# A change to a kernel

A Trainium2 kernel in raw Bass. Each change is traced through the code before it is run; then its result is given, and at the end why.

## The inputs

From the reference program:

~~~python
kernel_name = 'mk_lm_tower_d1_tok_ids4096_r4_dd9431'
~~~

The reference program's inputs, by name, type and shape:

~~~text
x: int32 [2, 2048]
L0_tok_W: float32 [1024, 4100]
L0_tok_b: float32 [1024]
L0_attn_w_qkv: float32 [1536, 1024]
L0_attn_b_qkv: float32 [1536]
L0_attn_w_o: float32 [1024, 1024]
L0_attn_b_o: float32 [1024]
L0_ffn_W_base: float32 [1024, 1024]
L0_ffn_b_base: float32 [1024]
L0_ffn_enc0: float32 [32, 1024]
L0_ffn_enc1: float32 [8, 1024]
L0_ffn_coefs0: float32 [3, 1024, 32]
L0_ffn_coefs1: float32 [3, 1024, 8]
L0_ffn_mask0: bool [3, 1024, 32]
L0_ffn_mask1: bool [3, 1024, 8]
~~~

## The kernel

This version passes the check below. Parts that the changes do not touch are left out, as marked.

~~~python
from contextlib import ExitStack
import numpy as np
import concourse.bass as bass
from concourse import mybir
P = 128
F32 = mybir.dt.float32
F32R = mybir.dt.float32r
BF16 = mybir.dt.bfloat16
I32 = mybir.dt.int32
U8 = mybir.dt.uint8
ALU = mybir.AluOpType
ACT = mybir.ActivationFunctionType
AX = mybir.AxisListType.X
BATCH, SEQ, D, VOCAB, ORDER = 2, 2048, 1024, 1024, 4
HEADS, KV_HEADS, HD = 32, 8, 32
GROUP = HEADS // KV_HEADS
Q_DIM, KV_DIM = HEADS * HD, KV_HEADS * HD
QKV_DIM = Q_DIM + 2 * KV_DIM
EPS = 1e-5
R0, R1, E = 32, 8, 3
R = R0 + R1
SBUF_BYTES = 212832
SCALING = 16.0 / 32.0
DC = D // P
TOKENS = BATCH * SEQ
CT = 512
CHUNKS = TOKENS // CT
TPC = CT // P
QK_TILES = (Q_DIM + KV_DIM) // P
Q_TILES = Q_DIM // P
TILES = TOKENS // P
W_SLOTS = 4
FOUR_EARLY = 2
WR_AT = (SBUF_BYTES - 4 * DC * R - 4 * 7 * P - 4 * 24 * D) // 4
NORM_BEHIND = 3
QT = SEQ // P
QC = SEQ // CT
ALL_HEADS = BATCH * HEADS
GROUPS = ALL_HEADS // GROUP
MASKED = -1e30
K_ROWS, M_ROW = 96, 96
class Steps:
    def __init__(self, eng, sem, base):
        self.eng, self.sem, self.at = eng, sem, base
    def do(self, ins):
        self.at = self.at + 1
        ins.then_inc(self.sem, 1)
        self.eng.wait_ge(self.sem, self.at)
def pass_waits(eng, passed):
    eng.sem_inc(passed, 1)
def stats_at(n):
    return (2, 4, 6, 8) if n == 0 else (0, 2, 4, 6)
def turns_at(n):
    return (6, 8) if n == 0 else (5, 7)
def load_queries(sp, hand, q_hi, q_lo, g, c):
    for r, q in enumerate((q_hi, q_hi, q_lo)):
        rows = q[g * P:(g + 1) * P, c * CT:(c + 1) * CT]
        sp.dma_start(hand.qs[c][r * HD:(r + 1) * HD].bitcast(F32), rows.rearrange("(h d) t -> d h t", d=HD)
                     ).then_inc(hand.q_loaded[c], 16)
def load_keys(sp, dst, strips, g, c, loaded):
    for r, k in enumerate(strips):
        sp.dma_start(dst[r * HD:(r + 1) * HD, c * CT:(c + 1) * CT].bitcast(F32),
                     k[g * HD:(g + 1) * HD, c * CT:(c + 1) * CT]).then_inc(loaded[c], 16)
class Handover:
    def __init__(self, nc, ctx):
        sb = lambda n, s, d: ctx.enter_context(nc.sbuf_tensor(n, s, d))
        sem = lambda n: ctx.enter_context(nc.semaphore(n))
        self.ident = sb("ident", [P, P], F32)
        with ExitStack() as of_b:
            held = lambda n, s, d: of_b.enter_context(nc.sbuf_tensor(n, s, d))
            self.consts_in, self.masks = held("consts_in", [P, 3, P], F32), held("masks", [P, 6, P], BF16)
        with ExitStack() as of_c:
            held = lambda n, s, d: of_c.enter_context(nc.sbuf_tensor(n, s, d))
# ... lines 74 to 77 left out
        with ExitStack() as of_a:
            held = lambda n, s, d: of_a.enter_context(nc.sbuf_tensor(n, s, d))
            self.hbuf = held("hbuf", [P, 2, TPC, D], F32)
        with ExitStack() as of_b:
            held = lambda n, s, d: of_b.enter_context(nc.sbuf_tensor(n, s, d))
            self.qs = [held(f"qs{c}", [P, GROUP, CT], F32R) for c in range(2)]
            self.k_max, self.k_score = held("k_max", [P, SEQ], F32R), held("k_score", [P, SEQ], F32R)
        with ExitStack() as of_prep:
            held = lambda n, s, d: of_prep.enter_context(nc.sbuf_tensor(n, s, d))
            held("below_prep", [P, 6 * D], F32)
            self.cf, self.mkf = held("cf", [P, DC, E, R], F32), held("mkf", [P, DC, E, R], F32)
        with ExitStack() as of_c:
            held = lambda n, s, d: of_c.enter_context(nc.sbuf_tensor(n, s, d))
# ... lines 91 to 94 left out
        with ExitStack() as early:
            held = lambda n, s, d: early.enter_context(nc.sbuf_tensor(n, s, d))
# ... lines 97 to 111 left out
def part_a(nc, hand, x_ctx, tables, tok_b, w_qkv_t, b_qk, b_v, rope, h_dram, q_hi, q_lo, k_hi, k_lo, v_dram, ident_in,
           mask_qk, mask_kq, coefs, mask, fourier_t):
    with ExitStack() as ctx:
        sb = lambda n, s, d: ctx.enter_context(nc.sbuf_tensor(n, s, d))
        sem = lambda n: ctx.enter_context(nc.semaphore(n))
# ... lines 117 to 141 left out
        tr_ps = ctx.enter_context(nc.psum_tensor("tr_ps", [P, 2, DC, P], F32))
        qk_ps = ctx.enter_context(nc.psum_tensor("qk_ps", [P, 2, CT], F32))
        v_ps = ctx.enter_context(nc.psum_tensor("v_ps", [P, 2, 512], F32))
# ... lines 145 to 162 left out
        LAST = CHUNKS - 1
# ... lines 164 to 175 left out
            def store_h(m, t):
                sp.wait_ge(h_ready, m * TPC + t + 1)
                sp.dma_start(h_dram[m * CT + t * P:m * CT + (t + 1) * P, :], hbuf[:, m % 2, t, :]
                             ).then_inc(h_stored[t], 16)
            def store_rotated(n, f):
                sp.wait_ge(rlo_done, n * QK_TILES + f + 1)
                b, cols = n // QC, slice((n % QC) * CT, (n % QC + 1) * CT)
                hi, lo, row = (q_hi, q_lo, b * Q_DIM + f * P) if f < Q_TILES else \
                    (k_hi, k_lo, b * KV_DIM + (f - Q_TILES) * P)
                for dst, src in ((hi, rot_hi), (lo, rot_lo)):
                    sp.dma_start(dst[row:row + P, cols], src[:, f % 2, :].bitcast(F32)).then_inc(rot_stored[f % 2], 16)
            def store_v(n, t):
                sp.wait_ge(v_done, n * TPC + t + 1)
                sp.dma_start(v_dram[n // QC, :, (n % QC) * TPC + t, :], vt[:, t, :]).then_inc(v_stored[t], 16)
# ... lines 190 to 226 left out
            def gather(m, t, k):
                if k == 0 and m == 1:
                    pool.wait_ge(w_lo_done, DC)
                if k == 0 and m >= 2:
                    pool.wait_ge(tr_ready, (m - 2) * TPC + t + 1)
                if m + k > 0:
                    pool.wait_ge(gathered[t], 16 * (m * ORDER + k))
                pass_waits(pool, pool_passed)
                j = t * ORDER + k
                nc.gpsimd.indirect_dma_start(
                    hbuf[:, m % 2, t, :], None, tables[k], bass.IndirectOffsetOnAxis(ap=idx[:, m, j:j + 1], axis=0),
                    compute_op=ALU.bypass if k == 0 else ALU.add).then_inc(gathered[t], 16)
# ... lines 239 to 256 left out
        def _(act):
# ... lines 258 to 261 left out
            def deviation(m, t):
                act.wait_ge(var_ready, m * TPC + t + 1)
                nc.scalar.activation(std[:], var[:], ACT.Sqrt).then_inc(std_ready, 1)
            def normalise(m, t):
                act.wait_ge(norm_ready, m * TPC + t + 1)
                act.wait_ge(h_stored[t], 16 * (m + 1))
                h = hbuf[:, m % 2, t, :]
                nc.scalar.activation(h, h, ACT.Identity, scale=rstd[:, t:t + 1], bias=shift[:, t:t + 1]
                                     ).then_inc(xn_ready, 1)
            def x_high(m, t):
                if m > 0 and t < 2:
                    act.wait_ge(qk_ready, m * QK_TILES)
                if m > 0 and t >= 2:
                    act.wait_ge(v_ready, (m - 1) * TPC + t + 1)
                act.wait_ge(tr_ready, m * TPC + t + 1)
                nc.scalar.copy(x_hi[:, :, t * P:(t + 1) * P], tr_ps[:, t % 2]).then_inc(x_hi_done, 1)
            def add_bias(n, f):
                at = n * QK_TILES + f
                act.wait_ge(qk_ready, at + 1)
                if at >= 2:
                    act.wait_ge(rot_done, at - 1)
                nc.scalar.activation(qf[:, f % 2, :], qk_ps[:, f % 2, :], ACT.Identity,
                                     bias=bqk[:, f:f + 1]).then_inc(qf_done, 1)
            def rot_high(n, f):
                at = n * QK_TILES + f
                act.wait_ge(rot_done, at + 1)
                if at >= 2:
                    act.wait_ge(rot_stored[f % 2], 32 * (at // 2))
                nc.scalar.copy(rot_hi[:, f % 2, :], qrot[:, f % 2, :]).then_inc(rhi_done, 1)
            for t in range(0, TPC, 2):
# ... lines 292 to 317 left out
        def _(dve):
# ... lines 319 to 323 left out
            LN_STEPS, ROT_STEPS = 4, 3
            def layer_norm(m, t):
# ... lines 326 to 328 left out
                dve.wait_ge(gathered[t], 16 * ORDER * (m + 1))
                nc.vector.tensor_tensor(h, h, tokb[:], ALU.add).then_inc(h_ready, 1)
                dve.wait_ge(h_ready, at + 1)
                step.do(nc.vector.bn_stats(stats[:, 0, :], h[:, 0:512]))
                step.do(nc.vector.bn_stats(stats[:, 1, :], h[:, 512:1024]))
                pass_waits(dve, dve_passed)
                step.do(nc.vector.bn_aggr(mv[:], stats[:].rearrange("p a s -> p (a s)")))
                nc.vector.tensor_scalar(var[:], mv[:, 1:2], EPS, None, ALU.add).then_inc(var_ready, 1)
                dve.wait_ge(std_ready, at + 1)
                if at >= TPC:
# ... lines 339 to 343 left out
            def x_low(m, t):
                dve.wait_ge(x_hi_done, m * TPC + t + 1)
                sl = slice(t * P, (t + 1) * P)
                nc.vector.tensor_tensor(x_lo[:, :, sl], tr_ps[:, t % 2], x_hi[:, :, sl].bitcast(F32),
                                        ALU.subtract).then_inc(x_lo_done, 1)
            swap = [i ^ 1 for i in range(32)]
            def rotate(n, f):
                at = n * QK_TILES + f
                step = Steps(dve, rot_step, at * ROT_STEPS)
                s = f % 2
                dve.wait_ge(qf_done, at + 1)
                if f == 0:
                    dve.wait_ge(tab_loaded, 16 * (n + 1))
                pass_waits(dve, dve_passed)
                step.do(nc.vector.stream_shuffle(qsw[:, s, :], qf[:, s, :], swap))
                step.do(nc.vector.tensor_tensor(qsw[:, s, :], qsw[:, s, :], tab[:, 1, :], ALU.mult))
                step.do(nc.vector.tensor_tensor(qrot[:, s, :], qf[:, s, :], tab[:, 0, :], ALU.mult))
                nc.vector.tensor_tensor(qrot[:, s, :], qrot[:, s, :], qsw[:, s, :], ALU.add).then_inc(rot_done, 1)
            def rot_low(n, f):
                dve.wait_ge(rhi_done, n * QK_TILES + f + 1)
                nc.vector.tensor_tensor(rot_lo[:, f % 2, :], qrot[:, f % 2, :], rot_hi[:, f % 2, :].bitcast(F32),
                                        ALU.subtract).then_inc(rlo_done, 1)
            def values(n, t):
                dve.wait_ge(v_ready, n * TPC + t + 1)
                if n > 0:
                    dve.wait_ge(v_stored[t], 16 * n)
                nc.vector.tensor_tensor(vt[:, t], v_ps[:, t % 2, 0:KV_DIM], bv[:], ALU.add).then_inc(v_done, 1)
            for t in range(0, TPC, 2):
                layer_norm(0, t)
# ... lines 373 to 395 left out
        def _(pe):
            pe.wait_ge(consts, 64)
            def transpose(m, t):
                at = m * TPC + t
                pe.wait_ge(xn_ready, at + 1)
                if at >= 2:
                    pe.wait_ge(x_lo_done, at - 1)
                for c in range(DC):
                    mm = nc.tensor.transpose(tr_ps[:, t % 2, c, :], hbuf[:, m % 2, t, c * P:(c + 1) * P],
                                             ident[:])
                mm.then_inc(tr_ready, 1)
            def queries_keys(n, f):
                at = n * QK_TILES + f
# ... lines 409 to 412 left out
                for c in range(DC):
                    w = (w_hi[:, c, f * P:(f + 1) * P], w_lo[:, c, f * P:(f + 1) * P])
                    x = (x_hi[:, c, :], x_lo[:, c, :])
                    for k, (a, b) in enumerate(((0, 0), (0, 1), (1, 0))):
                        mm = nc.tensor.matmul(qk_ps[:, f % 2, :], w[a], x[b], start=(c == 0 and k == 0),
                                              stop=(c == DC - 1 and k == 2))
                mm.then_inc(qk_ready, 1)
            def values(n, t):
                at = n * TPC + t
                pe.wait_ge(x_lo_done, at + 1)
                if at >= 2:
                    pe.wait_ge(v_done, at - 1)
                for c in range(DC):
                    w = (w_hi[:, c, Q_DIM + KV_DIM:], w_lo[:, c, Q_DIM + KV_DIM:])
                    x = (x_hi[:, c, t * P:(t + 1) * P], x_lo[:, c, t * P:(t + 1) * P])
                    for k, (a, b) in enumerate(((0, 0), (1, 0), (0, 1))):
                        mm = nc.tensor.matmul(v_ps[:, t % 2, 0:KV_DIM], x[b], w[a], start=(c == 0 and k == 0),
                                              stop=(c == DC - 1 and k == 2))
                mm.then_inc(v_ready, 1)
            transpose(0, 0)
            transpose(0, 1)
# ... lines 434 to 450 left out
def score_steps():
    return [(c, i) for c in range(QH) for i in [c] + list(range(c))]
def max_units():
    heads_of = lambda diagonal, t: GROUP // (t + 1) if diagonal and t < 2 else 1
    return [(c, kc, t, range(h, h + heads_of(kc == c, t))) for c in range(QC) for kc in range(c + 1)
            for t in range(TPC) for h in range(0, GROUP, heads_of(kc == c, t))]
def masked_late(unit):
    c, kc, t, heads = unit
    return kc == c and len(heads) == 1
QW = CT // 2
QH = SEQ // QW
STEPS, MAXES = score_steps(), max_units()
NS, NM = len(STEPS), len(MAXES)
FIRST_OF = [min(s for s, (c, _) in enumerate(STEPS) if c == k) for k in range(QH)]
LAST_OF = [max(s for s, (c, _) in enumerate(STEPS) if c == k) for k in range(QH)]
LAST_OF_ROWS = [LAST_OF[2 * k + 1] for k in range(QC)]
FIRST_OF_ROWS = [FIRST_OF[2 * k] for k in range(QC)]
K_LAST = [max(s for s, (_, i) in enumerate(STEPS) if i // 2 == k) for k in range(QC)]
K_FIRST = [min(s for s, (_, i) in enumerate(STEPS) if i // 2 == k) for k in range(QC)]
SLOTS, SUM_SLOTS = 8, 4
SCORE_SLOTS, MAX_BANKS = 2, 3
LAG = 3
def sum_sets():
    sets = []
    for c in range(QH):
        if c % 2 == 0:
            sets.append((FIRST_OF[c],))
        rest = range(FIRST_OF[c] + 1 - c % 2, LAST_OF[c] + 1)
        sets += [(k, k + 1) for k in rest[::2]]
    return sets
SETS = sum_sets()
SET_OF = [j for j, steps in enumerate(SETS) for s in steps]
DIRECT = [len(SETS) - k for k in (8, 6, 4, 2, 1)]
def unsummed(g, j):
    return g == GROUPS - 1 and j in DIRECT
def sums_made(g, j):
    return g * len(SETS) + sum(not unsummed(g, k) for k in range(j + 1))
LEAD, FIRST_LEAD = 18, 14
TURN_AFTER = 5
FOUR_AT, FOUR_EVERY, DELTA_AT, DELTA_EVERY = 8, 2, 50, 1
W_O_GROUP, DEN_GROUP, DEN_PARTS = 2, 11, 8
DEN_COLS = SEQ * HEADS // P // DEN_PARTS
W_IN, EARLY_W1 = 3, 3
def max_entries():
    ends = [max(n for n, u in enumerate(MAXES) if u[0] == c) for c in range(QC)]
    entries = []
    for n in range(NM):
        for c in range(QC - 1):
            if n == ends[c] + 1 + TURN_AFTER:
                entries.append((n * (NS - 1) // NM, "turn", c))
        entries.append((n * (NS - 1) // NM, "max", n))
    return entries + [(NS - 1, "turn", QC - 1)]
ENTRIES = max_entries()
NE = len(ENTRIES)
AT_STEP = [[n for n, e in enumerate(ENTRIES) if e[0] == k] for k in range(NS)]
TURN_OF = [[n for n, e in enumerate(ENTRIES) if e[1:] == ("turn", c)][0] for c in range(QC)]
K_MAX_LAST = [max(n for n, e in enumerate(ENTRIES) if e[1] == "max" and MAXES[e[2]][1] == k) for k in range(QC)]
LAST_MAX = [max(n for n, u in enumerate(MAXES) if u[0] == c) for c in range(QC)]
def entries_in(s, first, last):
    lead = lambda k: min(FIRST_LEAD + k + k // 3, k + LEAD) if first else k + LEAD
    return [(k // NS, n) for k in range(lead(s), lead(s + 1)) if k < NS or not last for n in AT_STEP[k % NS]]
def load_attended(sp, hand, o_dram, recip_dram, t):
    b, s, cols = t // QT, t % 2, slice((t % QT) * P, (t % QT + 1) * P)
    part = o_dram[b * Q_DIM:(b + 1) * Q_DIM, cols]
    sp.dma_start(hand.o_in[:, s, 0], part.rearrange("(c p) t -> p c t", p=P)).then_inc(hand.o_loaded[s], 16)
    by_head = recip_dram[b * HEADS:(b + 1) * HEADS, cols].rearrange("(c j) t -> j c t", j=P // HD)
    for j in range(P // HD):
        sp.dma_start(hand.o_in[j * HD:(j + 1) * HD, s, 1], by_head[j:j + 1].broadcast_to([HD, DC, P])
                     ).then_inc(hand.o_loaded[s], 16)
def part_b(nc, hand, w0_hi, w0_lo, q_hi, q_lo, k_hi, k_lo, v_dram, o_dram, den_dram, recip_dram, w_o_t, w_base_t,
           w1_dram, enc, fourier_t):
    with ExitStack() as ctx:
        sb = lambda n, s, d: ctx.enter_context(nc.sbuf_tensor(n, s, d))
        sem = lambda n: ctx.enter_context(nc.semaphore(n))
        hand.qs = hand.qs + [sb(f"qs{c}", [P, GROUP, CT], F32R) for c in range(2, QC)]
        qs, k_max, k_score, ident, masks = hand.qs, hand.k_max, hand.k_score, hand.ident, hand.masks
        vs = sb("vs", [P, QT, HD], F32)
        ones = sb("ones", [P, HD], F32)
        mpart = sb("mpart", [P, GROUP * TPC, QC], F32)
        mcol = sb("mcol", [P, GROUP * TPC], F32)
        m_hi = sb("m_hi", [GROUP * TPC, P], F32R)
        m_lo = sb("m_lo", [GROUP * TPC, P], F32R)
        w_raw = sb("w_raw", [P, D], F32)
        den = w_raw[:, 0:SEQ * HEADS // P]
        with ExitStack() as early:
            held = lambda n, rows, d: early.enter_context(nc.sbuf_tensor(n, [rows, D], d))
            enc_sb, tw = held("enc_sb", R, F32), held("tw", R, F32)
            enc_lo, tw_lo = held("enc_lo", R, F32R), held("tw_lo", R, F32R)
            enc3, tw3 = held("enc3", 3 * R, F32R), held("tw3", 3 * R, F32R)
        probs = sb("probs", [P, SLOTS, 2, GROUP, QW], F32)
        sums = sb("sums", [P, SUM_SLOTS, GROUP, QW], F32)
        od_sb = sb("od_sb", [P, 2, 2, QW], F32)
        ident_m, mqk = masks[:, 0, :], masks[:, 5, :]
        mkq = masks[:, 1:2, :].broadcast_to([P, 2, P])
        st_ps = ctx.enter_context(nc.psum_tensor("st_ps", [P, SCORE_SLOTS, GROUP, QW], F32))
        mx_ps = ctx.enter_context(nc.psum_tensor("mx_ps", [P, MAX_BANKS, CT], F32))
        od_ps = ctx.enter_context(nc.psum_tensor("od_ps", [P, 2, QW], F32))
        slot_ps = [st_ps[:, k].rearrange("p h q -> p (h q)") for k in range(SCORE_SLOTS)]
        q_loaded, k_max_loaded, stored, four_in = hand.q_loaded, hand.k_max_loaded, hand.stored, hand.four_in
        k_score_loaded = [sem(f"k_score_loaded{c}") for c in range(QC)]
        v_loaded = [sem(f"v_loaded{c}") for c in range(QC)]
        ones_done, k_ones_done = sem("ones_done"), sem("k_ones_done")
        enc_in, base_in = sem("enc_in"), [sem(f"base_in{c}") for c in range(DC)]
        enc_hi_done, enc_lo_done, enc_rows = sem("enc_hi_done"), sem("enc_lo_done"), sem("enc_rows")
        tw_ready, tw_done, tw_hi_done = sem("tw_ready"), sem("tw_done"), sem("tw_hi_done")
        tw_lo_done, tw_rows = sem("tw_lo_done"), sem("tw_rows")
        delta_ready, delta_taken = sem("delta_ready"), sem("delta_taken")
        w1_ready, w1_stored = sem("w1_ready"), sem("w1_stored")
        w_raw_in, w0_hi_done, w0_lo_done = sem("w_raw_in"), sem("w0_hi_done"), sem("w0_lo_done")
        den_loaded, den_inverted = sem("den_loaded"), sem("den_inverted")
        max_ready, max_done, max_all = sem("max_ready"), sem("max_done"), sem("max_all")
        m_hi_done, m_rows = sem("m_hi_done"), sem("m_rows")
        st_ready, exp_done = sem("st_ready"), sem("exp_done")
        sum_step, sum_done, batch_done = sem("sum_step"), sem("sum_done"), sem("batch_done")
        od_copied = sem("od_copied")
        LOAD, STORE = 3 * 16, 2 * 16
        block = ctx.enter_context(nc.Block())
        def groups(group):
            for g in range(GROUPS):
                group(g, g == 0, g == GROUPS - 1)
        @block.sync
        def _(sp):
            def load_q(g, c):
                load_queries(sp, hand, q_hi, q_lo, g, c)
            def load_k(dst, g, c, loaded):
                load_keys(sp, dst, (k_hi, k_lo, k_hi), g, c, loaded)
            def load_v(g, c):
                b, h = g // KV_HEADS, g % KV_HEADS
                sp.dma_start(vs[:, c * TPC:(c + 1) * TPC, :],
                             v_dram[b, :, c * TPC:(c + 1) * TPC, h * HD:(h + 1) * HD]).then_inc(v_loaded[c], 16)
            def store(g, c):
                sp.wait_ge(od_copied, g * QH + c + 1)
                sp.dma_start(o_dram[g * P:(g + 1) * P, c * QW:(c + 1) * QW], od_sb[:, c % 2, 0, :]
                             ).then_inc(stored[c % 2], 16)
                sp.dma_start(den_dram[g * GROUP:(g + 1) * GROUP, c * QW:(c + 1) * QW], od_sb[0:P:HD, c % 2, 1, :]
                             ).then_inc(stored[c % 2], 16)
            def send_rows(g, c):
                sp.wait_ge(m_hi_done, g * QC + c + 1)
                for r, m in enumerate((m_hi, m_lo)):
                    if r == 1:
                        sp.wait_ge(max_done, g * NE + TURN_OF[c] + 1)
                    sp.dma_start(qs[c][M_ROW + r:M_ROW + r + 1].bitcast(F32).rearrange("a h (t p) -> a (h t) p", p=P),
                                 m[:].bitcast(F32)).then_inc(m_rows, 16)
            def load_base(c):
                sp.dma_start(hand.base[:, c, :], w_base_t[c * P:(c + 1) * P, :]).then_inc(base_in[c], 16)
            def output_weight(g):
                c = g - W_O_GROUP
                if c == 0:
                    sp.wait_ge(w1_stored, 16 * DC)
                if 0 < c < DC:
                    sp.wait_ge(w0_lo_done, 2 * c)
                if 0 <= c < DC:
                    sp.dma_start(w_raw[:], w_o_t[c * P:(c + 1) * P, :]).then_inc(w_raw_in, 16)
            def first_reciprocals(g):
                parts = lambda a: a[0:HEADS].rearrange("h (a t) -> (h a) t", a=P // HEADS)
                if g == DEN_GROUP:
                    sp.wait_ge(w0_lo_done, 2 * DC)
                    for s in range(2):
                        sp.wait_ge(stored[s], STORE * (GROUPS // BATCH) * QH // 2)
                    sp.dma_start(den, parts(den_dram)).then_inc(den_loaded, 16)
                if g == DEN_GROUP + 2:
                    sp.wait_ge(den_inverted, DEN_PARTS)
                    sp.dma_start(parts(recip_dram), den).then_inc(hand.recip_stored, 16)
                if g == GROUPS - 1:
                    sp.wait_ge(hand.recip_stored, 16)
            def group(g, first, last):
                output_weight(g)
                first_reciprocals(g)
                def after_scores(s):
                    sp.wait_ge(st_ready, 2 * (g * NS + s + 1))
                def next_q(c):
                    if not last:
                        after_scores(LAST_OF_ROWS[c])
                        load_q(g + 1, c)
                    elif c < 2:
                        after_scores(LAST_OF_ROWS[c])
                        load_attended(sp, hand, o_dram, recip_dram, c)
                def next_k_max(c):
                    if not last:
                        sp.wait_ge(max_ready, g * NE + K_MAX_LAST[c] + 1)
                        load_k(k_max, g + 1, c, k_max_loaded)
                    elif c % 2 == 1:
                        sp.wait_ge(max_ready, g * NE + max(K_MAX_LAST[c - 1:c + 1]) + 1)
                        sp.dma_start(hand.w_in[c // 2][:], w1_dram[c // 2 * P:(c // 2 + 1) * P, :]
                                     ).then_inc(hand.w1_loaded[c // 2], 16)
                def next_k_score(c):
                    if not last:
                        after_scores(K_LAST[c])
                        load_k(k_score, g + 1, c, k_score_loaded)
                def next_v(c):
                    if not last:
                        sp.wait_ge(batch_done, g * NS + K_LAST[c] + 1)
                        load_v(g + 1, c)
                next_q(0)
                if not first:
                    store(g - 1, QH - 1)
                store(g, 0)
                send_rows(g, 2)
                next_k_max(0)
                store(g, 1)
                store(g, 2)
                next_q(1)
                next_k_max(1)
                store(g, 3)
                next_k_max(2)
                next_k_max(3)
                send_rows(g, 3)
                store(g, 4)
                next_q(2)
                if not last:
                    send_rows(g + 1, 0)
                store(g, 5)
                if not last:
                    send_rows(g + 1, 1)
                next_k_score(0)
                store(g, 6)
                next_k_score(1)
                next_v(0)
                next_k_score(2)
                next_v(1)
                next_q(3)
                next_k_score(3)
                next_v(2)
                next_v(3)
            def rows_sent(dst, row, src, sent):
                sp.dma_start(dst[row:row + R].bitcast(F32), src[0:R].bitcast(F32)).then_inc(sent, 16)
# ... lines 677 to 707 left out
        def _(pool):
# ... lines 709 to 726 left out
            step = Steps(pool, sum_step, 0)
            def probs_of(g, s, k, lo):
                return probs[:, (g * NS + s) % SLOTS, k, :, lo:QW]
            def exp_waited(g, s, k):
                pool.wait_ge(exp_done, 2 * (g * NS + s) + k + 1)
            def set_sum(g, j):
                q = sums_made(g, j) - 1
# ... lines 734 to 738 left out
                if len(wide) == 1:
                    exp_waited(g, diagonal[0], 1)
                    nc.gpsimd.tensor_tensor(at[:, :, P:QW], probs_of(g, diagonal[0], 0, P),
                                            probs_of(g, diagonal[0], 1, P), ALU.add).then_inc(sum_done, 1)
                    return
                exp_waited(g, *wide[1])
# ... lines 745 to 747 left out
                if diagonal:
                    lo, last = P, (diagonal[0], 1)
                else:
                    lo, last = 0, wide[3]
                exp_waited(g, *last)
                nc.gpsimd.tensor_tensor(at[:, :, lo:QW], at[:, :, lo:QW], probs_of(g, *last, lo), ALU.add
                                        ).then_inc(sum_done, 1)
            summed = [(g, j) for g in range(GROUPS) for j in range(len(SETS)) if not unsummed(g, j)]
            last_use = [g * NS + SETS[j][-1] for g, j in summed]
            for g in range(GROUPS):
                for j in range(len(SETS)):
                    if not unsummed(g, j):
                        set_sum(g, j)
        @block.scalar
        def _(act):
            def exps(g, s, half):
                c, i = STEPS[s]
                n, lo = g * NS + s, P if i == c and half == 1 else 0
                act.wait_ge(st_ready, 2 * n + half + 1)
                if half == 0 and n >= SLOTS:
                    g_old, s_old = divmod(n - SLOTS, NS)
                    act.wait_ge(batch_done, n - SLOTS + 1)
                    if not unsummed(g_old, SET_OF[s_old]):
                        act.wait_ge(sum_done, sums_made(g_old, SET_OF[s_old]))
                nc.scalar.activation(probs[:, n % SLOTS, half, :, lo:QW], st_ps[:, half, :, lo:QW], ACT.Exp,
                                     scale=float(HD) ** -0.5).then_inc(exp_done, 1)
            def take(g, c):
                act.wait_ge(batch_done, g * NS + LAST_OF[c] + 1)
                if g * QH + c >= 2:
                    act.wait_ge(stored[c % 2], STORE * (g * (QH // 2) + c // 2))
                nc.scalar.copy(od_sb[:, c % 2], od_ps[:]).then_inc(od_copied, 1)
            def weight_high(c, n):
                cols = slice(n * 512, (n + 1) * 512)
                act.wait_ge(w_raw_in, 16 * (c + 1))
                nc.scalar.copy(w0_hi[:, c, cols], w_raw[:, cols]).then_inc(w0_hi_done, 1)
            def group(g, first, last):
                for s in range(NS):
                    k = s - LAG - 1
                    if k % NS in LAST_OF and not (first and k < 0):
                        take(g if k >= 0 else g - 1, LAST_OF.index(k % NS))
                    for half in range(2):
                        exps(g, s, half)
                    if 0 <= g - W_O_GROUP < DC and s in (8, 10):
                        weight_high(g - W_O_GROUP, (8, 10).index(s))
            act.wait_ge(enc_in, 16)
            nc.scalar.copy(enc3[0:R], enc_sb[:]).then_inc(enc_hi_done, 1)
            act.wait_ge(tw_ready, DC)
            nc.scalar.activation(tw3[0:R], slot_ps[0][0:R, :], ACT.Identity, scale=SCALING).then_inc(tw_hi_done, 1)
            nc.scalar.activation(tw[:], slot_ps[0][0:R, :], ACT.Identity, scale=SCALING).then_inc(tw_done, 1)
            for c in range(DC):
                act.wait_ge(delta_ready, c + 1)
                nc.scalar.copy(hand.four[c][:], slot_ps[(c + 1) % 2]).then_inc(delta_taken, 1)
            groups(group)
            take(GROUPS - 1, QH - 1)
        @block.vector
        def _(dve):
            nc.vector.memset(ones[:], 1.0).then_inc(ones_done, 1)
            dve.wait_ge(hand.masks_done, 3)
            def row_max(g, n, unit):
                c, kc, t, heads = MAXES[unit]
                e, w = g * NE + n, CT if kc < c else (t + 1) * P
                rows = slice(heads[0] * TPC + t, heads[-1] * TPC + t + 1, TPC)
                scored = mx_ps[:, e % MAX_BANKS, 0:len(heads) * w].rearrange("p (h w) -> p h w", w=w)
                dve.wait_ge(max_ready, e + 1)
                if unit - 1 in LAST_MAX or (unit == 0 and g > 0):
                    dve.wait_ge(max_all, g * QC + c)
                if masked_late(MAXES[unit]):
                    over = masks[:, 5 - t:6].rearrange("p b w -> p (b w)")
                    nc.vector.tensor_tensor_reduce(scored[:, 0], scored[:, 0], over, 1.0, MASKED, ALU.add, ALU.max, mpart[:, rows, kc]).then_inc(max_done, 1)
                else:
                    nc.vector.tensor_reduce(mpart[:, rows, kc], scored, AX, ALU.max).then_inc(max_done, 1)
                if unit in LAST_MAX:
                    dve.wait_ge(max_done, e + 1)
                    nc.vector.tensor_reduce(mcol[:], mpart[:, :, 0:c + 1], AX, ALU.max).then_inc(max_all, 1)
            def maxima_rows(g, n, c):
                e = g * NE + n
                mt_ps = mx_ps[0:GROUP * TPC, e % MAX_BANKS, 0:P]
                dve.wait_ge(max_ready, e + 1)
                if g * QC + c > 0:
                    dve.wait_ge(m_rows, 32 * (g * QC + c))
                nc.vector.tensor_scalar(m_hi[:], mt_ps, -1.0, None, ALU.mult).then_inc(m_hi_done, 1)
                dve.wait_ge(m_hi_done, g * QC + c + 1)
                nc.vector.scalar_tensor_tensor(m_lo[:], mt_ps, -1.0, m_hi[:].bitcast(F32),
                                               ALU.mult, ALU.subtract).then_inc(max_done, 1)
            def take(g, n):
                _, what, which = ENTRIES[n]
                if what == "max":
                    row_max(g, n, which)
                else:
                    maxima_rows(g, n, which)
            def weight_low(c, n):
                cols = slice(n * 512, (n + 1) * 512)
                dve.wait_ge(w0_hi_done, 2 * c + n + 1)
                nc.vector.tensor_tensor(w0_lo[:, c, cols], w_raw[:, cols], w0_hi[:, c, cols].bitcast(F32), ALU.subtract
                                        ).then_inc(w0_lo_done, 1)
            def group(g, first, last):
                for s in range(NS):
                    for more, n in entries_in(s, first, last):
                        take(g + more, n)
                    if 0 <= g - W_O_GROUP < DC and s in (12, 14):
                        weight_low(g - W_O_GROUP, (12, 14).index(s))
                    if g == DEN_GROUP + 1 and s % 4 == 3 and s // 4 < DEN_PARTS:
                        part = den[:, s // 4 * DEN_COLS:(s // 4 + 1) * DEN_COLS]
                        dve.wait_ge(den_loaded, 16)
                        nc.vector.reciprocal(part, part).then_inc(den_inverted, 1)
            for k in range(FIRST_LEAD):
                for n in AT_STEP[k]:
                    take(0, n)
            groups(group)
        @block.tensor
        def _(pe):
            pe.wait_ge(hand.masks_done, 3)
            def row_scores(g, e, unit):
                c, kc, t, heads = MAXES[unit]
                if t == 0 and heads[0] == 0 and kc == 0:
                    pe.wait_ge(q_loaded[c], LOAD * (g + 1))
# ... lines 864 to 871 left out
                if diagonal and not late:
                    over = mqk.rearrange("p (h w) -> p h w", h=1).broadcast_to([P, many, P])
                    mm = nc.tensor.matmul(out[:, :, w - P:w], ident_m, over, start=False, stop=True)
                mm.then_inc(max_ready, 1)
            def turn(g, e, c):
                pe.wait_ge(max_all, g * QC + c + 1)
                nc.tensor.transpose(mx_ps[0:GROUP * TPC, e % MAX_BANKS, 0:P], mcol[:], ident[:]).then_inc(max_ready, 1)
            def give(g, n):
                _, what, which = ENTRIES[n]
                e = g * NE + n
                if e >= MAX_BANKS:
                    pe.wait_ge(max_done, e - (MAX_BANKS - 1))
                if what == "max":
                    row_scores(g, e, which)
                else:
                    turn(g, e, which)
            def scores(g, s, half):
                c, i = STEPS[s]
                n, kt, diagonal = g * NS + s, 2 * i + half, i == c
                lo = P if diagonal and half == 1 else 0
                if s in FIRST_OF_ROWS and half == 0:
                    pe.wait_ge(m_rows, 32 * (g * QC + FIRST_OF_ROWS.index(s) + 1))
                if s in K_FIRST and half == 0:
                    pe.wait_ge(k_score_loaded[i // 2], LOAD * (g + 1))
                if n > 0:
                    pe.wait_ge(exp_done, 2 * n + half - 1)
                elif half == 0:
                    pe.wait_ge(delta_taken, DC)
                    pe.wait_ge(k_ones_done, 1)
                    pe.wait_ge(ones_done, 1)
                at = c % 2 * QW
                for h in range(0, GROUP, 2):
                    out = st_ps[:, half, h:h + 2, :]
                    mm = nc.tensor.matmul(out[:, :, lo:QW], k_score[0:M_ROW + 2, kt * P:(kt + 1) * P],
                                          qs[c // 2][0:M_ROW + 2, h:h + 2, at + lo:at + QW], start=True,
                                          stop=not diagonal)
                    if diagonal:
                        mm = nc.tensor.matmul(out[:, :, lo:lo + P], ident_m, mkq, start=False, stop=True)
                mm.then_inc(st_ready, 1)
            def values(g, s):
                c, i = STEPS[s]
                n = g * NS + s
                if s in K_FIRST:
                    pe.wait_ge(v_loaded[i // 2], 16 * (g + 1))
                if s in FIRST_OF and g * QH + c > 0:
                    pe.wait_ge(od_copied, g * QH + c)
                for k in range(2):
                    lo = P if i == c and k == 1 else 0
                    for h in range(GROUP):
                        mm = nc.tensor.matmul(od_ps[h * HD:(h + 1) * HD, 0, lo:QW], vs[:, 2 * i + k, :],
                                              probs[:, n % SLOTS, k, h, lo:QW], start=s in FIRST_OF and k == 0,
                                              stop=False)
                return mm
            def denominators(g, s):
                c, i = STEPS[s]
                n, j = g * NS + s, SET_OF[s]
# ... lines 928 to 938 left out
            def straight(g, s):
                c, i = STEPS[s]
                n = g * NS + s
                for k in range(2):
                    lo = P if i == c and k == 1 else 0
                    for h in range(GROUP):
                        mm = nc.tensor.matmul(od_ps[h * HD:(h + 1) * HD, 1, lo:QW], ones[:],
                                              probs[:, n % SLOTS, k, h, lo:QW], start=False, stop=s in LAST_OF and k == 1)
                return mm
            def products(g, s):
                mm = values(g, s)
                if unsummed(g, SET_OF[s]):
                    mm = straight(g, s)
                elif s == SETS[SET_OF[s]][-1]:
                    mm = denominators(g, s)
                mm.then_inc(batch_done, 1)
            def batch(g, s):
                if s >= 0:
                    products(g, s)
                elif g > 0:
                    products(g - 1, s + NS)
            def group(g, first, last):
                for s in range(NS):
                    entries = entries_in(s, first, last)
                    ends = min(2, len(entries) // 2)
                    for more, n in entries[:ends]:
                        give(g + more, n)
                    scores(g, s, 0)
                    for more, n in entries[ends:len(entries) - ends]:
                        give(g + more, n)
                    scores(g, s, 1)
                    for more, n in entries[len(entries) - ends:]:
                        give(g + more, n)
                    batch(g, s - LAG)
            def fourier(c):
                if c == 0:
                    pe.wait_ge(hand.prep, 4)
                pe.wait_ge(four_in[c], 16)
                for n in range(2):
                    mm = nc.tensor.matmul(slot_ps[0][0:R, n * 512:(n + 1) * 512], hand.wr[:, c, :],
                                          hand.four[c][:, n * 512:(n + 1) * 512], start=(c == 0), stop=(c == DC - 1))
                mm.then_inc(tw_ready, 1)
            def delta(c):
                if c == 0:
                    pe.wait_ge(enc_rows, 32)
                    pe.wait_ge(tw_rows, 32)
                if c >= 2:
                    pe.wait_ge(delta_taken, c - 1)
                for n in range(2):
                    mm = nc.tensor.matmul(slot_ps[(c + 1) % 2][:, n * 512:(n + 1) * 512], enc3[:, c * P:(c + 1) * P],
                                          tw3[:, n * 512:(n + 1) * 512], start=True, stop=True)
                mm.then_inc(delta_ready, 1)
            upfront = [n for k in range(FIRST_LEAD) for n in AT_STEP[k]]
            for j, n in enumerate(upfront):
# ... lines 993 to 998 left out
            for s in range(NS - LAG, NS):
                pe.wait_ge(exp_done, 2 * ((GROUPS - 1) * NS + s + 1))
                batch(GROUPS - 1, s)
def part_c(nc, hand, w0_hi, w0_lo, o_dram, den_dram, recip_dram, h_dram, w1_dram, b_o, b_base, out):
    with ExitStack() as ctx:
        sb = lambda n, s, d: ctx.enter_context(nc.sbuf_tensor(n, s, d))
        sem = lambda n: ctx.enter_context(nc.semaphore(n))
# ... lines 1006 to 1016 left out
        t2_ps = ctx.enter_context(nc.psum_tensor("t2_ps", [P, DC, P], F32))
        o_ps = ctx.enter_context(nc.psum_tensor("oc_ps", [P, D], F32))
        f_ps = ctx.enter_context(nc.psum_tensor("f_ps", [P, D], F32))
        second_ps = ctx.enter_context(nc.psum_tensor("second_ps", [P, D], F32))
# ... lines 1021 to 1023 left out
        B_STORES = 2 * 16 * GROUPS * QH // 2
# ... lines 1025 to 1034 left out
        O_LOAD = 16 * (1 + P // HD)
        block = ctx.enter_context(nc.Block())
        @block.sync
        def _(sp):
            def load_o(t):
                if t == QT:
                    sp.wait_ge(recip_stored, 32)
                load_attended(sp, hand, o_dram, recip_dram, t)
            def load_h(t):
                sp.dma_start(h_in[:, t % 2, :], h_dram[t * P:(t + 1) * P, :]).then_inc(h_loaded[t % 2], 16)
            def load_w1(c):
                if c >= W_IN:
                    sp.wait_ge(w_lo_done, c - W_IN + 1)
                sp.dma_start(w_in[c % W_IN][:], w1_dram[c * P:(c + 1) * P, :]).then_inc(w1_loaded[c % W_IN], 16)
            load_h(0)
            sp.dma_start(bo[:], b_o.rearrange("(a d) -> a d", a=1).broadcast_to([P, D])).then_inc(bo_in, 16)
            load_w1(2)
            load_h(1)
            sp.dma_start(bb[:], b_base.rearrange("(a d) -> a d", a=1).broadcast_to([P, D])).then_inc(bb_in, 16)
            for c in range(W_IN, 6):
                load_w1(c)
# ... lines 1056 to 1078 left out
        def _(pool):
            pool.wait_ge(bo_in, 16)
            for t in range(TILES):
                pool.wait_ge(h_loaded[t % 2], 16 * (t // 2 + 1))
                nc.gpsimd.tensor_tensor(h_in[:, t % 2, :], h_in[:, t % 2, :], bo[:], ALU.add).then_inc(hb_done, 1)
                if t == 0:
                    pool.wait_ge(bb_in, 16)
                pool.wait_ge(xn_ready, t + 1)
                nc.gpsimd.tensor_tensor(h1[:, t % 2, :], h1[:, t % 2, :], bb[:], ALU.add).then_inc(h1b_done, 1)
        @block.scalar
        def _(act):
            def a_high(t):
                act.wait_ge(a_ready, t + 1)
                if t >= 1:
                    act.wait_ge(o_ready, t)
                nc.scalar.copy(a_hi[:], a_f[:]).then_inc(a_hi_done, 1)
            def x_high(t):
                act.wait_ge(t2_ready, t + 1)
                if t >= 1:
                    act.wait_ge(f_ready, t)
                nc.scalar.copy(x_hi[:], t2_ps[:]).then_inc(x_hi_done, 1)
            def weight_high(c):
                act.wait_ge(w1_loaded[c % W_IN], 16 * (c // W_IN + 1))
                nc.scalar.copy(w1_hi[:, c, :], w_in[c % W_IN][:]).then_inc(w_hi_done, 1)
            a_high(0)
# ... lines 1104 to 1106 left out
            for t in range(TILES):
                act.wait_ge(var_ready, t + 1)
                nc.scalar.activation(std[:], var[:], ACT.Sqrt).then_inc(std_ready, 1)
                if t == 0:
# ... lines 1111 to 1116 left out
        def _(dve):
            LN_STEPS = 4
            def weight_low(c):
                dve.wait_ge(w_hi_done, c + 1)
                nc.vector.tensor_tensor(w1_lo[:, c, :], w_in[c % W_IN][:], w1_hi[:, c, :].bitcast(F32), ALU.subtract
                                        ).then_inc(w_lo_done, 1)
            def attended(t):
                dve.wait_ge(o_loaded[t % 2], O_LOAD * (t // 2 + 1))
                if t >= 1:
                    dve.wait_ge(a_lo_done, t)
                nc.vector.tensor_tensor(a_f[:], o_in[:, t % 2, 0], o_in[:, t % 2, 1], ALU.mult).then_inc(a_ready, 1)
            def a_low(t):
                dve.wait_ge(a_hi_done, t + 1)
                nc.vector.tensor_tensor(a_lo[:], a_f[:], a_hi[:].bitcast(F32), ALU.subtract).then_inc(a_lo_done, 1)
            def normalised(t):
# ... lines 1132 to 1136 left out
                else:
                    dve.wait_ge(stored[s], B_STORES)
                nc.vector.tensor_tensor(h1[:, s, :], out_ps(t)[:], h_in[:, s, :], ALU.add).then_inc(h1_done, 1)
                dve.wait_ge(h1_done, t + 1)
                st = Steps(dve, ln_step, t * LN_STEPS)
# ... lines 1142 to 1144 left out
                st.do(nc.vector.bn_aggr(mv[:], stats[:].rearrange("p a s -> p (a s)")))
                nc.vector.tensor_scalar(var[:], mv[:, 1:2], EPS, None, ALU.add).then_inc(var_ready, 1)
                dve.wait_ge(std_ready, t + 1)
                st.do(nc.vector.reciprocal(rstd[:], std[:]))
# ... lines 1149 to 1152 left out
            def finished(t):
                dve.wait_ge(f_ready, t + 1)
                dve.wait_ge(h1b_done, t + 1)
                nc.vector.tensor_tensor(h1[:, t % 2, :], f_ps[:], h1[:, t % 2, :], ALU.add).then_inc(out_done, 1)
            def x_low(t):
                dve.wait_ge(x_hi_done, t + 1)
                nc.vector.tensor_tensor(x_lo[:], t2_ps[:], x_hi[:].bitcast(F32), ALU.subtract).then_inc(x_lo_done, 1)
# ... lines 1160 to 1182 left out
            def product(into, x, l):
                for c in range(DC):
                    for k, (a, b) in enumerate(((0, 0), (0, 1), (1, 0))):
                        for n in range(2):
                            mm = nc.tensor.matmul(into[:, n * 512:(n + 1) * 512], x[a][:, c, :],
                                                  (w_hi, w_lo)[b][l][:, c, n * 512:(n + 1) * 512],
                                                  start=(c == 0 and k == 0), stop=(c == DC - 1 and k == 2))
                return mm
            def attention_out(t):
                pe.wait_ge(a_lo_done, t + 1)
                if t >= 2:
                    pe.wait_ge(h1_done, t)
                product(out_ps(t), (a_hi, a_lo), 0).then_inc(o_ready, 1)
            def turn_x(t):
                pe.wait_ge(xn_ready, t + 1)
                if t >= 1:
                    pe.wait_ge(x_lo_done, t)
                for c in range(DC):
                    mm = nc.tensor.transpose(t2_ps[:, c, :], xn[:, c * P:(c + 1) * P], ident[:])
                mm.then_inc(t2_ready, 1)
            def last_layer(t):
                pe.wait_ge(x_lo_done, t + 1)
                if t >= 1:
                    pe.wait_ge(out_done, t)
                product(f_ps, (x_hi, x_lo), 1).then_inc(f_ready, 1)
# ... lines 1208 to 1218 left out
def build(nc, x_ctx, t0, t1, t2, t3, tok_b, w_qkv_t, b_qk, b_v, w_o_t, b_o, w_base_t, b_base, enc, coefs, mask,
          rope, fourier_t, ident, mask_qk, mask_kq, out):
    scratch = lambda n, s, d: nc.dram_tensor(n, s, d, kind="Internal").ap()
# ... lines 1222 to 1231 left out
    with ExitStack() as ctx:
# ... lines 1233 to 1235 left out
        w0_hi, w0_lo = (ctx.enter_context(nc.sbuf_tensor(n, [P, DC, D], F32R)) for n in ("w0_hi", "w0_lo"))
# ... lines 1237 to 1239 left out
def rope_table():
    inv = (1.0 / np.float32(10000.0) ** (np.arange(0, HD, 2, dtype=np.float32) / np.float32(HD))).astype(np.float32)
    ang = np.arange(SEQ, dtype=np.float32)[:, None] * inv[None, :]
    cos, sin = np.cos(ang).T, np.sin(ang).T
    cos = np.repeat(cos, 2, axis=0)
    sin = np.stack([-sin, sin], axis=1).reshape(HD, SEQ)
    tab = np.tile(np.stack([cos, sin], axis=1), (P // HD, 1, 1))
    tab = tab.reshape(P, 2, QC, CT).transpose(2, 0, 1, 3)
    return np.ascontiguousarray(np.concatenate([tab] * BATCH)).astype(np.float32)
def fourier_matrix_t():
    n = D
    o = np.arange(n)
    rows = np.zeros((n, n))
    rows[0] = 1.0 / np.sqrt(n)
    f = np.arange(1, (n - 1) // 2 + 1)
    ang = 2.0 * np.pi * ((f[:, None] * o[None, :]) % n) / n
    rows[1:2 * len(f):2] = np.sqrt(2.0 / n) * np.cos(ang)
    rows[2:2 * len(f) + 1:2] = np.sqrt(2.0 / n) * np.sin(ang)
    rows[n - 1] = np.where(o % 2 == 0, 1.0, -1.0) / np.sqrt(n)
    return rows.astype(np.float32)
def kernel(**inputs):
# ... lines 1261 to 1291 left out
    for name, value in arrays.items():
        value = np.ascontiguousarray(value)
        maps[f"in_{name}"] = value
        args.append(nc.dram_tensor(f"in_{name}", value.shape, mybir.dt.from_np(value.dtype), kind="ExternalInput").ap())
    args.append(nc.dram_tensor("out_dram", (TOKENS, D), F32, kind="ExternalOutput").ap())
# ... lines 1297 to 1300 left out
~~~

## The check

Each version is built for the chip and then run in the instruction-level simulator with its race detector on. The run must end, and the outputs must be finite and agree with the reference within bounds. A version can fail by a data race, a semaphore race, a deadlock, NaN or inf, wrong values, a read of memory that it has not written, or a refusal by the build. The simulator fills memory that was never written with NaN and refuses most reads of bytes that still belong to an earlier tile.

## Change 1, to the kernel above

~~~diff
--- before.py
+++ after.py
@@ -541,7 +541,7 @@
         sums = sb("sums", [P, SUM_SLOTS, GROUP, QW], F32)
         od_sb = sb("od_sb", [P, 2, 2, QW], F32)
         ident_m, mqk = masks[:, 0, :], masks[:, 5, :]
-        mkq = masks[:, 1:2, :].broadcast_to([P, 2, P])
+        mkq = masks[:, 1:2, :].broadcast_to([P, GROUP, P])
         st_ps = ctx.enter_context(nc.psum_tensor("st_ps", [P, SCORE_SLOTS, GROUP, QW], F32))
         mx_ps = ctx.enter_context(nc.psum_tensor("mx_ps", [P, MAX_BANKS, CT], F32))
         od_ps = ctx.enter_context(nc.psum_tensor("od_ps", [P, 2, QW], F32))
@@ -560,7 +560,7 @@
         den_loaded, den_inverted = sem("den_loaded"), sem("den_inverted")
         max_ready, max_done, max_all = sem("max_ready"), sem("max_done"), sem("max_all")
         m_hi_done, m_rows = sem("m_hi_done"), sem("m_rows")
-        st_ready, exp_done = sem("st_ready"), sem("exp_done")
+        st_ready, st_masked, exp_done = sem("st_ready"), sem("st_masked"), sem("exp_done")
         sum_step, sum_done, batch_done = sem("sum_step"), sem("sum_done"), sem("batch_done")
         od_copied = sem("od_copied")
         LOAD, STORE = 3 * 16, 2 * 16
@@ -763,7 +763,10 @@
             def exps(g, s, half):
                 c, i = STEPS[s]
                 n, lo = g * NS + s, P if i == c and half == 1 else 0
-                act.wait_ge(st_ready, 2 * n + half + 1)
+                if i == c:
+                    act.wait_ge(st_masked, 2 * (g * QH + c) + half + 1)
+                else:
+                    act.wait_ge(st_ready, 2 * n + half + 1)
                 if half == 0 and n >= SLOTS:
                     g_old, s_old = divmod(n - SLOTS, NS)
                     act.wait_ge(batch_done, n - SLOTS + 1)
@@ -835,6 +838,11 @@
                     row_max(g, n, which)
                 else:
                     maxima_rows(g, n, which)
+            def mask_scores(g, s, half):
+                lo = half * P
+                at = st_ps[:, half, :, lo:lo + P]
+                dve.wait_ge(st_ready, 2 * (g * NS + s) + half + 1)
+                nc.vector.tensor_tensor(at, at, mkq, ALU.add).then_inc(st_masked, 1)
             def weight_low(c, n):
                 cols = slice(n * 512, (n + 1) * 512)
                 dve.wait_ge(w0_hi_done, 2 * c + n + 1)
@@ -842,7 +850,11 @@
                                         ).then_inc(w0_lo_done, 1)
             def group(g, first, last):
                 for s in range(NS):
-                    for more, n in entries_in(s, first, last):
+                    entries = entries_in(s, first, last)
+                    ends, diagonal = min(2, len(entries) // 2), STEPS[s][0] == STEPS[s][1]
+                    for j, (more, n) in enumerate(entries):
+                        if diagonal and j in (ends, len(entries) - ends):
+                            mask_scores(g, s, 0 if j == ends else 1)
                         take(g + more, n)
                     if 0 <= g - W_O_GROUP < DC and s in (12, 14):
                         weight_low(g - W_O_GROUP, (12, 14).index(s))
@@ -904,9 +916,7 @@
                     out = st_ps[:, half, h:h + 2, :]
                     mm = nc.tensor.matmul(out[:, :, lo:QW], k_score[0:M_ROW + 2, kt * P:(kt + 1) * P],
                                           qs[c // 2][0:M_ROW + 2, h:h + 2, at + lo:at + QW], start=True,
-                                          stop=not diagonal)
-                    if diagonal:
-                        mm = nc.tensor.matmul(out[:, :, lo:lo + P], ident_m, mkq, start=False, stop=True)
+                                          stop=True)
                 mm.then_inc(st_ready, 1)
             def values(g, s):
                 c, i = STEPS[s]
~~~

### Trace

1. The diff, in order.
 - `mkq` grows from [P, 2, P] to [P, GROUP, P], a broadcast view of the BF16 `masks`.
 - A semaphore `st_masked` is added.
 - `exps` on the Scalar engine waits on `st_masked` at `2*(g*QH+c)+half+1` when `i == c`, else on `st_ready` as before.
 - `mask_scores` is new on the Vector engine: it adds `mkq` in place to `st_ps[:, half, :, lo:lo+P]` after `st_ready`.
 - The Vector `group` loop calls it inside the entry loop, at `j in (ends, len(entries) - ends)`.
 - The PE's masking matmul is removed, and the score matmul gets `stop=True`.

2. Operands of the new add. `at` is [128, 4, 128] F32 in PSUM, and `mkq` is [128, 4, 128] BF16 in SBUF with stride 0 over heads. There is one PSUM tensor input and one SBUF input, and the output is 4-byte. The Trainium skill's PSUM page allows the Vector engine at most one tensor input from PSUM and 4-byte writes, so both rules hold. The masks are covered by `dve.wait_ge(hand.masks_done, 3)` at the top of the block. Among the printed lines, the other use of `mkq` was the removed matmul.

3. Banks. One `st_ps` slot is 4 * 256 * 4 = 4096 bytes, so two banks per half. Half 0 and half 1 share no bank. The add waits for `st_ready`, which `mm.then_inc(st_ready, 1)` raises on the last matmul of that half. Matmuls complete in program order, so both head pairs have landed. The next PE write to that half waits for `exp_done` at `2*n + half - 1`. For half 0 of step 1 that is 1, which comes from `exps(0,0,0)`, itself behind `st_masked >= 1`. Half 0 is therefore ordered.

4. How often is `mask_scores` called? This needs the entry counts.
 - QC = 4 and QH = 8, so NS = 1+2+...+8 = 36.
 - A diagonal row chunk gives 1+2+4+4 = 11 units and an off-diagonal one 16. NM = 4*11 + 6*16 = 140.
 - Max unit n is placed at step n*35//140 = n//4, so steps 0 to 34 carry four max entries each.
 - The unit ends are 10, 37 and 80, so the turns fall at units 16, 43 and 86, which are steps 4, 10 and 21. The last turn is at step 35. Those first three steps hold 5 entries, and step 35 holds 1.

5. The first trip, g = 0, s = 0. `STEPS[0]` is (0, 0), a diagonal. `lead(0)` = 14 and `lead(1)` = min(15, 19) = 15, so `entries` is AT_STEP[14], four entries (58 to 61). `ends` = min(2, 4//2) = 2 and `len(entries) - ends` = 2. The tuple is (2, 2). The loop meets j = 2 once and evaluates `0 if j == ends else 1` as 0. Half 0 is masked and half 1 is not. `st_masked` reaches 1 here.

6. Is half 1 masked somewhere else? `mask_scores` has a single call site, so `mask_scores(0, 0, 1)` is never issued. `exps(0, 0, 1)` waits for `st_masked >= 2`.

7. Does that stall at once? The PE at s = 1 gives two entries (62, 63), then runs `scores(0,1,0)`, which waits for `exp_done >= 1` and gets it from `exps(0,0,0)`. `st_ready` becomes 3. On the Vector side s = 1 is (1, 1), also a diagonal. `lead(1)` = 15 and `lead(2)` = 16, so again four entries and the tuple (2, 2). `mask_scores(0,1,0)` waits for `st_ready >= 3` and raises `st_masked` to 2. That releases `exps(0,0,1)`, which reads unmasked half 1 scores. The value is wrong, but the read is ordered: `st_ready >= 3` lies behind `scores(0,0,1)` in PE order. `exp_done` becomes 2.

8. Next on the Scalar engine is `exps(0,1,0)`: n = 1, c = 1, so it needs `st_masked >= 2*1 + 0 + 1 = 3`. The count stands at 2. The third increment can come only from the next diagonal step on the Vector engine. s = 2 is (1, 0), not diagonal; s = 3 is (2, 2). Its call `mask_scores(0,3,0)` needs `st_ready >= 7`.

9. Can the PE reach 7? `scores(0,1,1)` waits for `exp_done >= 2`, which is met, so `st_ready` is 4. At s = 2, `lead(2)` = 16 and `lead(3)` = 18, which gives eight entries and `ends` = 2. The PE gives entries 66 and 67, then `scores(0,2,0)` waits for `exp_done >= 2*2 + 0 - 1 = 3`. `exp_done` 3 is the increment of `exps(0,1,0)`. The PE stops at `st_ready` = 4.

10. The Vector engine at s = 2 takes 66 and 67, then entry 68 waits for `max_ready >= 69`, which the PE would give only after `scores(0,2,0)`. The cycle is closed: Scalar on `st_masked` 3, PE on `exp_done` 3, Vector on `max_ready` 69. All three queues are in order and no other engine increments these semaphores in the printed code.

11. Could left-out lines alter this? The upfront PE loop and the middle of `row_scores` are partly hidden, but they contain no added increment of `st_masked`, since the diff shows its only one. The counts of entries come from printed code.

12. The last group, briefly. `lead(s)` = s + 18, and `if k < NS or not last` removes everything for s >= 18. Diagonal steps 21 and 28 then have empty `entries`, so neither half would be masked. This is a second place of the same kind, met far later.

13. A race before the stall? `st_masked` is raised by the Vector engine alone, in order. Half 1 is rewritten by `scores(0,1,1)` only after `exp_done >= 2`. Nothing unordered appears in the first two steps. The unmasked exponentials of step 0 would reach a product only in `batch(0, 0)` at s = 3, which the PE never reaches, so wrong values come second. The forecast is a hang in group 0, certain on every schedule, because four entries make both insertion points coincide.

Verdict before the run: it deadlocks (chance of passing: 2 in 100).

### Result

The version deadlocked.

~~~text
DeadlockException: Deadlock detected!
simulate(): machine quiescent with 46 timeline(s) still parked — deadlock:
  core 0 I-10807: parked on SemWait { wait: SyncWait { sync_type: semaphore, id: 212, ant_name: Some("st_masked"), wait_mode: sem_ge_imm, wait_value: Some(3), wait_reg: None }, receive_overhead_ns: 8 }
  core 0 I-14809: parked on SemWait { wait: SyncWait { sync_type: semaphore, id: 206, ant_name: Some("max_ready"), wait_mode: sem_ge_imm, wait_value: Some(69), wait_reg: None }, receive_overhead_ns: 7 }
[cut]
~~~

## Trying a fix

Steps 4 to 10 and 12 found it: coinciding insertion points skip half 1, leaving the Scalar engine on `st_masked` 3 and the Vector engine on `max_ready` 69; the cut message omits the PE. Repair must place both calls independently, also where `entries` is empty.

~~~diff
--- before.py
+++ after.py
@@ -853,8 +853,10 @@
                     entries = entries_in(s, first, last)
                     ends, diagonal = min(2, len(entries) // 2), STEPS[s][0] == STEPS[s][1]
-                    for j, (more, n) in enumerate(entries):
-                        if diagonal and j in (ends, len(entries) - ends):
-                            mask_scores(g, s, 0 if j == ends else 1)
-                        take(g + more, n)
+                    for j in range(len(entries) + 1):
+                        for half, after in enumerate((ends, len(entries) - ends)):
+                            if diagonal and j == after:
+                                mask_scores(g, s, half)
+                        for more, n in entries[j:j + 1]:
+                            take(g + more, n)
                     if 0 <= g - W_O_GROUP < DC and s in (12, 14):
                         weight_low(g - W_O_GROUP, (12, 14).index(s))
~~~

Each diagonal step now raises `st_masked` twice, half 0 first, in the order in which the PE issues entries and scores, even with no entries in the last group. The new risk is a cycle through `m_rows`, since the exponentials now wait on the Vector engine; the printed turns at steps 3, 17, 22 and 28 need only rows sent from earlier steps. Left-out startup lines and the in-place add's values remain small risks. Chance of passing: 90 in 100.

The patched version passed the check.

The pass confirms that both halves get masked on every diagonal step, the last group's empty `entries` included; the patched version was not run on a chip. The patch cures the fault and gives up nothing of the change. "turns at steps 3, 17, 22 and 28" holds from group 1 to the last group but one: group 0 takes its first two turns upfront and its third at step 5, and the last group has no turns at steps 22 and 28. The "Left-out startup lines" were a guess.

## Why change 1 failed

The rule comes from the code: where each increment adds 1, as on `st_masked`, a wait for a count needs at least that many increments, and `exps` counts two for each diagonal step, so each diagonal step owes one `mask_scores` call per half, whatever `entries` holds. Before the change the masking matmul stood inside `scores`, ahead of `mm.then_inc(st_ready, 1)`, so no entry count could skip it. The code's in-order waits form the same cycle on a chip, so a chip would hang too.

The trace in hindsight. The forecast was right. Steps 5 and 6 decided it, and both hold. The entry counts recount as the trace has them: 140 max units, four per step from 0 to 34, turns at units 16, 43 and 86, entries 58 to 61 at s = 0, and eight entries at s = 2. Step 11 names the partly hidden upfront loop and `row_scores`, and the message fits them. Step 12's second fault, diagonal steps 21 and 28 of the last group, was never reached by the failing run. The patched version does not have it, because its loop runs over `range(len(entries) + 1)` and so tests both insertion points even when `entries` is empty.

To carry over. When per-step work is inserted inside a loop over a list of varying length by comparing indices, compute the indices for the shortest and usual lengths. Check that each piece of work is reached even where they coincide or the list is empty, then compare the resulting increments with the counts that other engines wait for.
